# A change to a kernel

A Trainium2 kernel in Tile. Each change is traced through the code before it is run; then its result is given, and at the end why.

## The inputs

The reference program's inputs, by name, type and shape:

~~~text
x: float32 [1, 384, 384, 128]
L0_conv_norm_g: float32 [128]
L0_conv_norm_b: float32 [128]
L0_conv_Wl: float32 [128, 128]
L0_conv_bl: float32 [128]
L0_conv_Wlg: float32 [128, 128]
L0_conv_blg: float32 [128]
L0_conv_Wr: float32 [128, 128]
L0_conv_br: float32 [128]
L0_conv_Wrg: float32 [128, 128]
L0_conv_brg: float32 [128]
L0_conv_onorm_g: float32 [128]
L0_conv_onorm_b: float32 [128]
L0_conv_Wout: float32 [128, 128]
L0_conv_bout: float32 [128]
L0_conv_Wg: float32 [128, 128]
L0_conv_bg: float32 [128]
L1_conv_W_left: float32 [128, 128]
L1_conv_b_left: float32 [128]
L1_conv_W_right: float32 [128, 128]
L1_conv_b_right: float32 [128]
L1_conv_W_gate: float32 [128, 128]
L1_conv_b_gate: float32 [128]
L1_conv_W_eq: float32 [128, 128]
L1_conv_b_eq: float32 [128]
L1_conv_W_out: float32 [128, 128]
L1_conv_b_out: float32 [128]
L1_conv_ln_scale: float32 [128]
L1_conv_ln_bias: float32 [128]
~~~

## The kernel

This version passes the check below.

~~~python
from contextlib import ExitStack
import concourse.bass as bass
import concourse.tile as tile
from concourse import mybir
from concourse.masks import make_identity
from concourse._compat import with_exitstack
F32 = mybir.dt.float32
AF = mybir.ActivationFunctionType
ALU = mybir.AluOpType
PSUM = bass.MemoryType.PSUM
DRAM = bass.MemoryType.DRAM
P = 128
EPS = 1e-5
@with_exitstack
def triangle_then_gated_row_kernel(ctx: ExitStack, tc: tile.TileContext, a: dict, out: bass.AP):
    nc = tc.nc
    x = a["x"].rearrange("b i j c -> (b i) j c")
    y = out.rearrange("b i j c -> (b i) j c")
    N, _, C = x.shape
    H = a["L0_conv_Wl"].shape[1]
    assert C == P and H == P and N % P == 0
    NB = N // P
    G = 64
    NG = N // G
    XR = 16
    RG = 4
    cpool = ctx.enter_context(tc.tile_pool(name="const", bufs=1))
    dpool = ctx.enter_context(tc.tile_pool(name="scratch", bufs=1, space=DRAM))
    lr_d = dpool.tile([H, N, N, 2], F32, name="lr_d")
    core_d = dpool.tile([N, H, N], F32, name="core_d")
    def const(shape, name):
        return cpool.tile(shape, F32, tag=name, name=name)
    def load(dst, src):
        nc.sync.dma_start(out=dst, in_=src)
    def column(name):
        t = const([P, 1], "col_" + name)
        load(t, a[name].rearrange("(p o) -> p o", o=1))
        return t
    def matrix(name):
        t = const([P, P], "mat_" + name)
        load(t, a[name])
        return t
    ident = const([P, P], "ident")
    make_identity(nc, ident)
    avg = const([P, P], "avg")
    nc.vector.memset(avg, 1.0 / P)
    mhalf = const([P, XR], "mhalf")
    nc.vector.memset(mhalf, -0.5)
    wcat = const([P, 4 * H], "wcat")
    bcat = const([1, 4 * H], "bcat")
    for n, (w, b) in enumerate((("Wl", "bl"), ("Wr", "br"), ("Wlg", "blg"), ("Wrg", "brg"))):
        load(wcat[:, n * H:(n + 1) * H], a["L0_conv_" + w])
        load(bcat[:, n * H:(n + 1) * H], a["L0_conv_" + b].rearrange("(o h) -> o h", o=1))
    g0, b0 = column("L0_conv_norm_g"), column("L0_conv_norm_b")
    go, bo = column("L0_conv_onorm_g"), column("L0_conv_onorm_b")
    wout0, bout0 = matrix("L0_conv_Wout"), column("L0_conv_bout")
    wg0, bg0 = matrix("L0_conv_Wg"), column("L0_conv_bg")
    wleft, bleft = matrix("L1_conv_W_left"), column("L1_conv_b_left")
    weq, beq = matrix("L1_conv_W_eq"), column("L1_conv_b_eq")
    wright, bright = matrix("L1_conv_W_right"), column("L1_conv_b_right")
    wgate, bgate = matrix("L1_conv_W_gate"), column("L1_conv_b_gate")
    wout1, bout1 = matrix("L1_conv_W_out"), column("L1_conv_b_out")
    lns, lnb = const([P, C], "lns"), const([P, C], "lnb")
    load(lns, a["L1_conv_ln_scale"].partition_broadcast(P))
    load(lnb, a["L1_conv_ln_bias"].partition_broadcast(P))
    wz = const([P, 4 * H], "wz")
    wc = const([P, C], "wc")
    bz = const([P, 1], "bz")
    with tc.tile_pool(name="prep", bufs=1) as pp, tc.tile_pool(name="prep_ps", bufs=1, space=PSUM) as ps:
        d = pp.tile([P, 1], F32, name="d")
        nc.vector.tensor_sub(d, b0, g0)
        m1 = pp.tile([P, P], F32, name="m1")
        nc.vector.tensor_scalar(m1, avg, d, None, ALU.mult)
        p1 = ps.tile([P, 4 * H], F32, name="p1")
        nc.tensor.matmul(p1, lhsT=m1, rhs=wcat, start=True, stop=False)
        nc.tensor.matmul(p1, lhsT=avg[0:1, :], rhs=bcat, start=False, stop=True)
        nc.vector.scalar_tensor_tensor(wz, wcat, g0, p1, ALU.mult, ALU.add)
        m2 = pp.tile([P, P], F32, name="m2")
        nc.vector.tensor_scalar(m2, avg, go, -1.0, ALU.mult, ALU.mult)
        p2 = ps.tile([P, C], F32, name="p2")
        nc.tensor.matmul(p2, lhsT=m2, rhs=wout0, start=True, stop=True)
        nc.vector.scalar_tensor_tensor(wc, wout0, go, p2, ALU.mult, ALU.add)
        p3 = ps.tile([P, 1], F32, name="p3")
        nc.tensor.matmul(p3, lhsT=wout0, rhs=bo, start=True, stop=True)
        nc.vector.tensor_add(bz, p3, bout0)
        nc.vector.tensor_add(wleft, wleft, weq)
        nc.vector.tensor_add(bleft, bleft, beq)
        nc.vector.tensor_scalar(bright, bright, float(N), None, ALU.mult)
    with tc.tile_pool(name="p1x", bufs=3) as xp, tc.tile_pool(name="p1lr", bufs=2) as lrp, \
         tc.tile_pool(name="p1w", bufs=3) as wp, \
         tc.tile_pool(name="p1t", bufs=2, space=PSUM) as tps, \
         tc.tile_pool(name="p1p", bufs=3, space=PSUM) as pps:
        chunks = [(ig, kb, c) for ig in range(NG) for kb in range(NB) for c in range(G // XR)]
        NQ = XR // 4
        loaded, normed = {}, {}
        def load_chunk(n):
            if n < len(chunks):
                ig, kb, c = chunks[n]
                i0 = ig * G + c * XR
                xt = xp.tile([P, XR, C], F32, tag="xt", name="xt")
                load(xt, x[i0:i0 + XR, kb * P:(kb + 1) * P, :].rearrange("i k c -> k i c"))
                loaded[n] = xt
        lr = {}
        def stats(n, q):
            if q == 0:
                normed[n] = [wp.tile(s, F32, tag=t, name=t) for t, s in
                             (("st", [P, XR, 6]), ("mv", [P, XR, 2]), ("rs", [P, XR]))]
            st, mv, rs = normed[n]
            for r in range(4 * q, 4 * q + 4):
                nc.vector.bn_stats(st[:, r, :], loaded[n][:, r, :])
            for r in range(4 * q, 4 * q + 4):
                nc.vector.bn_aggr(mv[:, r, :], st[:, r, :])
            if q == NQ - 1:
                nc.gpsimd.tensor_scalar(rs, mv[:, :, 1], EPS, 1.0, ALU.add, ALU.mult)
                nc.gpsimd.tensor_tensor(rs, rs, mhalf[:, :XR], ALU.pow)
        def front(n, q):
            xt, (_, mv, rs) = loaded[n], normed[n]
            z = wp.tile([P, 4, C], F32, tag="z", name="z")
            pt = tps.tile([P, 4, P], F32, tag="pt", name="pt")
            for r in range(4):
                rr = 4 * q + r
                nc.vector.tensor_scalar(
                    z[:, r, :], xt[:, rr, :], mv[:, rr, 0:1], rs[:, rr:rr + 1], ALU.subtract, ALU.mult
                )
                nc.tensor.transpose(pt[:, r, :], z[:, r, :], ident)
            zt = wp.tile([P, 4, P], F32, tag="zt", name="zt")
            nc.scalar.activation(zt, pt, AF.Identity, bias=1.0)
            return zt
        def back(n, q, zt):
            ig, kb, c = chunks[n]
            if c == 0 and q == 0:
                lr[ig, kb] = lrp.tile([P, H, G, 2], F32, tag="lr", name="lr")
            t = lr[ig, kb]
            for h2 in range(2):
                pr = pps.tile([P, 2, 4 * H], F32, tag="pr", name="pr")
                for r in range(2):
                    nc.tensor.matmul(pr[:, r, :], lhsT=zt[:, 2 * h2 + r, :], rhs=wz, start=True, stop=True)
                sg = wp.tile([P, 2, 2 * H], F32, tag="sg", name="sg")
                nc.scalar.activation(sg, pr[:, :, 2 * H:], AF.Sigmoid)
                i0 = c * XR + 4 * q + 2 * h2
                nc.vector.tensor_tensor(
                    t[:, :, i0:i0 + 2, :].rearrange("k h i s -> k i s h"),
                    pr[:, :, :2 * H].rearrange("k i (s h) -> k i s h", s=2),
                    sg.rearrange("k i (s h) -> k i s h", s=2),
                    ALU.mult,
                )
            if c == G // XR - 1 and q == NQ - 1:
                nc.sync.dma_start(
                    out=lr_d[:, kb * P:(kb + 1) * P, ig * G:(ig + 1) * G, :].rearrange("h k i s -> k h (i s)"),
                    in_=lr.pop((ig, kb)).rearrange("k h i s -> k h (i s)"),
                )
        for n in range(3):
            load_chunk(n)
        steps = [(n, q) for n in range(len(chunks)) for q in range(NQ)]
        for k in range(NQ + 1):
            stats(*steps[k])
        zt = front(*steps[0])
        for k, (n, q) in enumerate(steps):
            ahead = front(*steps[k + 1]) if k + 1 < len(steps) else None
            back(n, q, zt)
            if k + NQ + 1 < len(steps):
                stats(*steps[k + NQ + 1])
            zt = ahead
            if q == NQ - 1:
                del loaded[n], normed[n]
                load_chunk(n + 3)
    with tc.tile_pool(name="p2in", bufs=4) as inp, tc.tile_pool(name="p2out", bufs=3) as op, \
         tc.tile_pool(name="p2ps", bufs=2, space=PSUM) as ps:
        loaded = {}
        def load_h(h):
            if h < H:
                t = inp.tile([P, NB, N, 2], F32, tag="lrh", name="lrh")
                load(t.rearrange("p b i s -> p b (i s)"), lr_d[h].rearrange("(b p) i s -> p b (i s)", p=P))
                loaded[h] = t
        for h in range(3):
            load_h(h)
        for h in range(H):
            load_h(h + 3)
            t = loaded.pop(h)
            pc = ps.tile([P, NB, 512], F32, tag="pc", name="pc")
            ct = op.tile([P, NB, N], F32, tag="ct", name="ct")
            for ib in range(NB):
                for kb in range(NB):
                    nc.tensor.matmul(
                        pc[:, ib, :N], lhsT=t[:, kb, ib * P:(ib + 1) * P, 0], rhs=t[:, kb, :, 1],
                        start=(kb == 0), stop=(kb == NB - 1),
                    )
                if ib % 2 == 0:
                    nc.vector.tensor_copy(ct[:, ib, :], pc[:, ib, :N])
                else:
                    nc.scalar.copy(ct[:, ib, :], pc[:, ib, :N])
            nc.sync.dma_start(out=core_d[:, h, :].rearrange("(b p) j -> p b j", p=P), in_=ct)
    with tc.tile_pool(name="p3in", bufs=3) as inp, tc.tile_pool(name="p3out", bufs=3) as op, \
         tc.tile_pool(name="p3w", bufs=3) as wp, tc.tile_pool(name="p3s", bufs=4) as sp, \
         tc.tile_pool(name="p3ps", bufs=4, space=PSUM) as ps, \
         tc.tile_pool(name="p3ps2", bufs=2, space=PSUM) as ps2:
        def bank(name):
            return ps.tile([P, 512], F32, tag="bank", name=name)
        def work(name):
            return wp.tile([P, N], F32, tag=name, name=name)
        cols = [slice(b * P, (b + 1) * P) for b in range(NB)]
        loaded, rows = {}, {}
        yts = {}
        def load_rows(i0):
            if i0 < N:
                xt = inp.tile([P, RG, NB, C], F32, tag="xt", name="xt")
                load(xt, x[i0:i0 + RG].rearrange("i (b p) c -> p i b c", p=P))
                ct = inp.tile([P, RG, N], F32, tag="ct", name="ct")
                load(ct, core_d[i0:i0 + RG].rearrange("i h j -> h i j"))
                loaded[i0] = xt, ct
        def block_stats(mv, src):
            st = sp.tile([P, NB, 6], F32, tag="st", name="st")
            for b in range(NB):
                nc.vector.bn_stats(st[:, b, :], src[:, cols[b]])
            for b in range(NB):
                nc.vector.bn_aggr(mv[:, b, :], st[:, b, :])
        def tick(t):
            r0, r1, r2, r3, r4 = (rows.get(t - d) for d in range(5))
            mv = sp.tile([P, 2, NB, 2], F32, tag="mv", name="mv")
            rs = sp.tile([P, 2, NB], F32, tag="rs", name="rs")
            if r1:
                pg = bank("pg")
                nc.tensor.matmul(pg[:, :N], lhsT=wg0, rhs=r1["xT"], start=True, stop=True)
                gT = work("gT")
                nc.scalar.activation(gT, pg[:, :N], AF.Sigmoid, bias=bg0)
            if r3:
                py = ps2.tile([P, 512], F32, tag="py", name="py")
                for s in cols:
                    nc.tensor.matmul(py[:, s], lhsT=r3["u"][:, s], rhs=r3["wo"], start=True, stop=False)
                    nc.tensor.matmul(
                        py[:, s], lhsT=r3["res"][:, s], rhs=ident, start=False, stop=True, is_transpose=True
                    )
                block_stats(mv[:, 1], py)
                r3.update(py=py, mv=mv, rs=rs)
            if r2:
                pl, pg2 = bank("pl"), bank("pg2")
                nc.tensor.matmul(pl[:, N:N + 1], lhsT=wright, rhs=r2["tot"], start=True, stop=True)
                nc.tensor.matmul(pg2[:, :N], lhsT=wgate, rhs=r2["x1T"], start=True, stop=True)
                nc.tensor.matmul(pl[:, :N], lhsT=wleft, rhs=r2["x1T"], start=True, stop=True)
                g2 = work("g2")
                nc.scalar.activation(g2, pg2[:, :N], AF.Sigmoid, bias=bgate)
                rsum = sp.tile([P, 1], F32, tag="rsum", name="rsum")
                nc.vector.tensor_add(rsum, pl[:, N:N + 1], bright)
                wo = wp.tile([P, C], F32, tag="wo", name="wo")
                nc.gpsimd.tensor_scalar(wo, wout1, rsum, 1.0, ALU.mult, ALU.mult)
                res = work("res")
                nc.vector.tensor_scalar(res, r2["x1T"], bout1, None, ALU.add)
                u = work("u")
                nc.vector.scalar_tensor_tensor(u, pl[:, :N], bleft, g2, ALU.add, ALU.mult)
                r2.update(u=u, wo=wo, res=res)
            if r0:
                pxt, pcn = bank("pxt"), bank("pcn")
                pr = ps2.tile([P, 512], F32, tag="pr", name="pr")
                for b, s in enumerate(cols):
                    nc.tensor.transpose(pcn[:, s], r0["c"][:, s], ident)
                for b, s in enumerate(cols):
                    nc.tensor.transpose(pxt[:, s], r0["x"][:, b, :], ident)
                for s in cols:
                    nc.tensor.matmul(pr[:, s], lhsT=r0["c"][:, s], rhs=wc, start=True, stop=True)
                xT = work("xT")
                sums = sp.tile([P, 2], F32, tag="sums", name="sums")
                nc.scalar.activation(xT, pxt[:, :N], AF.Identity, accum_out=sums[:, 0:1])
                block_stats(mv[:, 0], pcn)
                r0.update(xT=xT, sums=sums, pr=pr, rs0=rs)
            lo, hi = (0 if r0 else 1), (2 if r3 else 1)
            if lo < hi:
                nc.gpsimd.tensor_scalar(rs[:, lo:hi], mv[:, lo:hi, :, 1], EPS, 1.0, ALU.add, ALU.mult)
                nc.gpsimd.tensor_tensor(
                    rs[:, lo:hi], rs[:, lo:hi], mhalf[:, :(hi - lo) * NB].rearrange("p (a b) -> p a b", b=NB), ALU.pow
                )
            if r1:
                v = work("v")
                pvt = bank("pvt")
                for b, s in enumerate(cols):
                    nc.scalar.activation(v[:, s], r1["pr"][:, s], AF.Identity, scale=r1["rs0"][:, 0, b:b + 1])
                    nc.tensor.transpose(pvt[:, s], v[:, s], ident)
                gz, x1T = work("gz"), work("x1T")
                tot = sp.tile([P, 1], F32, tag="tot", name="tot")
                nc.vector.scalar_tensor_tensor(
                    gz, pvt[:, :N], bz, gT, ALU.add, ALU.mult, accum_out=r1["sums"][:, 1:2]
                )
                nc.vector.tensor_add(x1T, gz, r1["xT"])
                nc.vector.tensor_add(tot, r1["sums"][:, 0:1], r1["sums"][:, 1:2])
                r1.update(x1T=x1T, tot=tot)
            if r4:
                mv4, rs4, yt = r4["mv"][:, 1], r4["rs"][:, 1], r4["y"]
                nm = sp.tile([P, NB], F32, tag="nm", name="nm")
                nc.vector.scalar_tensor_tensor(nm, mv4[:, :, 0], -1.0, rs4, ALU.mult, ALU.mult)
                for b, s in enumerate(cols):
                    nc.scalar.activation(
                        yt[:, b, :], r4["py"][:, s], AF.Identity, bias=nm[:, b:b + 1], scale=rs4[:, b:b + 1]
                    )
                nc.gpsimd.tensor_tensor(yt, yt, lns.unsqueeze(1).to_broadcast([P, NB, C]), ALU.mult)
                nc.gpsimd.tensor_tensor(yt, yt, lnb.unsqueeze(1).to_broadcast([P, NB, C]), ALU.add)
        load_rows(0)
        load_rows(RG)
        for t in range(N + 4):
            if t < N:
                r = t % RG
                if r == 0:
                    load_rows(t + 2 * RG)
                    xt, ct = loaded.pop(t)
                    yt = op.tile([P, RG, NB, C], F32, tag="yt", name="yt")
                    yts[t] = yt
                rows[t] = {"x": xt[:, r], "c": ct[:, r], "y": yt[:, r]}
            tick(t)
            done = t - 4
            rows.pop(done, None)
            if done >= 0 and done % RG == RG - 1:
                i0 = done - RG + 1
                nc.sync.dma_start(out=y[i0:i0 + RG].rearrange("i (b p) c -> p i b c", p=P), in_=yts.pop(i0))
_INS = [
    "x",
    "L0_conv_norm_g", "L0_conv_norm_b", "L0_conv_Wl", "L0_conv_bl", "L0_conv_Wlg", "L0_conv_blg",
    "L0_conv_Wr", "L0_conv_br", "L0_conv_Wrg", "L0_conv_brg", "L0_conv_onorm_g", "L0_conv_onorm_b",
    "L0_conv_Wout", "L0_conv_bout", "L0_conv_Wg", "L0_conv_bg",
    "L1_conv_W_left", "L1_conv_b_left", "L1_conv_W_right", "L1_conv_b_right", "L1_conv_W_gate",
    "L1_conv_b_gate", "L1_conv_W_eq", "L1_conv_b_eq", "L1_conv_W_out", "L1_conv_b_out",
    "L1_conv_ln_scale", "L1_conv_ln_bias",
]
def kernel(**inputs):
    import numpy as np
    import concourse.bacc as bacc
    from concourse.bass_utils import run_bass_kernel_spmd
    nc = bacc.Bacc("TRN2", target_bir_lowering=False, num_devices=1)
    arrays, aps = {}, {}
    for name in _INS:
        v = np.ascontiguousarray(inputs[name])
        arrays[f"in_{name}_dram"] = v
        aps[name] = nc.dram_tensor(f"in_{name}_dram", v.shape, mybir.dt.from_np(v.dtype), kind="ExternalInput").ap()
    out = nc.dram_tensor("out_0_dram", inputs["x"].shape, F32, kind="ExternalOutput").ap()
    with tile.TileContext(nc, schedule_with_timeline_sim=True) as tc:
        triangle_then_gated_row_kernel(tc, aps, out)
    r = run_bass_kernel_spmd(nc, [arrays], core_ids=[0])
    return r.results[0]["out_0_dram"]
~~~

## The check

Each version is built for the chip and then run in the instruction-level simulator with its race detector on. The run must end, and the outputs must be finite and agree with the reference within bounds. A version can fail by a data race, a semaphore race, a deadlock, NaN or inf, wrong values, a read of memory that it has not written, or a refusal by the build. The simulator fills memory that was never written with NaN and refuses most reads of bytes that still belong to an earlier tile. Tile gives a tile its slot at its first write; tiles of one tag take their slots in the order in which the code first writes them, while other ready work may be reordered; a deadlock over slots is found when the kernel is built. The race detector takes semaphore waits and drains, with what follows from them, as order. Queue order serves between TensorE's matmuls and transposes, except in the row-tile case below; on another engine it does not order a compute instruction's write after an earlier compute instruction's read, whatever the distance. It also counts as data races, when nothing orders them, two engines on one PSUM bank and 32-partition quadrant, reads included; two matmuls from different row tiles of one tiling mode into one bank and quadrant; and two Pool instructions in which different Q7 cores both read or both write the same 16 partitions, the cores being counted from each operand's start partition. A wait on an engine's compute instruction covers its earlier compute instructions. Most reads of SBUF or PSUM bytes last written under another tensor's name are refused, padding included.

## Change 1, to the kernel above

~~~diff
--- before.py
+++ after.py
@@ -48,9 +48,18 @@
     nc.vector.memset(mhalf, -0.5)
     wcat = const([P, 4 * H], "wcat")
     bcat = const([1, 4 * H], "bcat")
-    for n, (w, b) in enumerate((("Wl", "bl"), ("Wr", "br"), ("Wlg", "blg"), ("Wrg", "brg"))):
-        load(wcat[:, n * H:(n + 1) * H], a["L0_conv_" + w])
-        load(bcat[:, n * H:(n + 1) * H], a["L0_conv_" + b].rearrange("(o h) -> o h", o=1))
+    with tc.tile_pool(name="stage", bufs=1) as stp:
+        wst = stp.tile([P, 4 * H], F32, name="wst")
+        bst = stp.tile([1, 4 * H], F32, name="bst")
+        for n, (w, b) in enumerate((("Wl", "bl"), ("Wr", "br"), ("Wlg", "blg"), ("Wrg", "brg"))):
+            load(wst[:, n * H:(n + 1) * H], a["L0_conv_" + w])
+            load(bst[:, n * H:(n + 1) * H], a["L0_conv_" + b].rearrange("(o h) -> o h", o=1))
+        for t, st in ((wcat, wst), (bcat, bst)):
+            for g in range(2):
+                nc.vector.tensor_copy(
+                    t[:, g * 2 * H:(g + 1) * 2 * H].rearrange("p (h s) -> p s h", s=2),
+                    st[:, g * 2 * H:(g + 1) * 2 * H].rearrange("p (s h) -> p s h", s=2),
+                )
     g0, b0 = column("L0_conv_norm_g"), column("L0_conv_norm_b")
     go, bo = column("L0_conv_onorm_g"), column("L0_conv_onorm_b")
     wout0, bout0 = matrix("L0_conv_Wout"), column("L0_conv_bout")
@@ -90,22 +99,23 @@
          tc.tile_pool(name="p1w", bufs=3) as wp, \
          tc.tile_pool(name="p1t", bufs=2, space=PSUM) as tps, \
          tc.tile_pool(name="p1p", bufs=3, space=PSUM) as pps:
-        chunks = [(ig, kb, c) for ig in range(NG) for kb in range(NB) for c in range(G // XR)]
+        chunks = [(kb, ig, c) for kb in range(NB) for ig in range(NG) for c in range(G // XR)]
         NQ = XR // 4
+        HS = H // NQ
         loaded, normed = {}, {}
         def load_chunk(n):
             if n < len(chunks):
-                ig, kb, c = chunks[n]
+                kb, ig, c = chunks[n]
                 i0 = ig * G + c * XR
                 xt = xp.tile([P, XR, C], F32, tag="xt", name="xt")
                 load(xt, x[i0:i0 + XR, kb * P:(kb + 1) * P, :].rearrange("i k c -> k i c"))
                 loaded[n] = xt
-        lr = {}
+        lr, full = {}, []
         def stats(n, q):
             if q == 0:
                 normed[n] = [wp.tile(s, F32, tag=t, name=t) for t, s in
-                             (("st", [P, XR, 6]), ("mv", [P, XR, 2]), ("rs", [P, XR]))]
-            st, mv, rs = normed[n]
+                             (("st", [P, XR, 6]), ("mv", [P, XR, 2]), ("rs", [P, XR]), ("sh", [P, XR]))]
+            st, mv, rs, sh = normed[n]
             for r in range(4 * q, 4 * q + 4):
                 nc.vector.bn_stats(st[:, r, :], loaded[n][:, r, :])
             for r in range(4 * q, 4 * q + 4):
@@ -113,21 +123,34 @@
             if q == NQ - 1:
                 nc.gpsimd.tensor_scalar(rs, mv[:, :, 1], EPS, 1.0, ALU.add, ALU.mult)
                 nc.gpsimd.tensor_tensor(rs, rs, mhalf[:, :XR], ALU.pow)
-        def front(n, q):
-            xt, (_, mv, rs) = loaded[n], normed[n]
+                nc.gpsimd.tensor_tensor(sh, mv[:, :, 0], rs, ALU.mult)
+                nc.gpsimd.tensor_scalar(sh, sh, -1.0, 1.0, ALU.mult, ALU.add)
+        def scale(n, q):
+            xt, (_, _, rs, sh) = loaded[n], normed[n]
             z = wp.tile([P, 4, C], F32, tag="z", name="z")
+            for r in range(4):
+                rr = 4 * q + r
+                nc.gpsimd.tensor_scalar(
+                    z[:, r, :], xt[:, rr, :], rs[:, rr:rr + 1], sh[:, rr:rr + 1], ALU.mult, ALU.add
+                )
+            return z
+        def front(z):
             pt = tps.tile([P, 4, P], F32, tag="pt", name="pt")
             for r in range(4):
-                rr = 4 * q + r
-                nc.vector.tensor_scalar(
-                    z[:, r, :], xt[:, rr, :], mv[:, rr, 0:1], rs[:, rr:rr + 1], ALU.subtract, ALU.mult
-                )
                 nc.tensor.transpose(pt[:, r, :], z[:, r, :], ident)
             zt = wp.tile([P, 4, P], F32, tag="zt", name="zt")
-            nc.scalar.activation(zt, pt, AF.Identity, bias=1.0)
+            nc.scalar.copy(zt, pt)
             return zt
+        def store_slice():
+            if full:
+                kb, ig, hs, t = full.pop(0)
+                nc.sync.dma_start(
+                    out=lr_d[hs:hs + HS, kb * P:(kb + 1) * P, ig * G:(ig + 1) * G, :].rearrange(
+                        "h k i s -> k h (i s)"),
+                    in_=t[:, hs:hs + HS].rearrange("k h i s -> k h (i s)"),
+                )
         def back(n, q, zt):
-            ig, kb, c = chunks[n]
+            kb, ig, c = chunks[n]
             if c == 0 and q == 0:
                 lr[ig, kb] = lrp.tile([P, H, G, 2], F32, tag="lr", name="lr")
             t = lr[ig, kb]
@@ -139,31 +162,35 @@
                 nc.scalar.activation(sg, pr[:, :, 2 * H:], AF.Sigmoid)
                 i0 = c * XR + 4 * q + 2 * h2
                 nc.vector.tensor_tensor(
-                    t[:, :, i0:i0 + 2, :].rearrange("k h i s -> k i s h"),
-                    pr[:, :, :2 * H].rearrange("k i (s h) -> k i s h", s=2),
-                    sg.rearrange("k i (s h) -> k i s h", s=2),
+                    t[:, :, i0:i0 + 2, :],
+                    pr[:, :, :2 * H].rearrange("k i (h s) -> k h i s", s=2),
+                    sg.rearrange("k i (h s) -> k h i s", s=2),
                     ALU.mult,
                 )
             if c == G // XR - 1 and q == NQ - 1:
-                nc.sync.dma_start(
-                    out=lr_d[:, kb * P:(kb + 1) * P, ig * G:(ig + 1) * G, :].rearrange("h k i s -> k h (i s)"),
-                    in_=lr.pop((ig, kb)).rearrange("k h i s -> k h (i s)"),
-                )
+                full.extend((kb, ig, hs, t) for hs in range(0, H, HS))
         for n in range(3):
             load_chunk(n)
         steps = [(n, q) for n in range(len(chunks)) for q in range(NQ)]
-        for k in range(NQ + 1):
+        for k in range(NQ):
             stats(*steps[k])
-        zt = front(*steps[0])
+        zs = {k: scale(*steps[k]) for k in range(2)}
+        zt = front(zs.pop(0))
         for k, (n, q) in enumerate(steps):
-            ahead = front(*steps[k + 1]) if k + 1 < len(steps) else None
+            if k + 2 < len(steps):
+                zs[k + 2] = scale(*steps[k + 2])
+            ahead = front(zs.pop(k + 1)) if k + 1 < len(steps) else None
             back(n, q, zt)
-            if k + NQ + 1 < len(steps):
-                stats(*steps[k + NQ + 1])
+            if k + NQ < len(steps):
+                stats(*steps[k + NQ])
             zt = ahead
             if q == NQ - 1:
                 del loaded[n], normed[n]
                 load_chunk(n + 3)
+            elif q == 0:
+                store_slice()
+        while full:
+            store_slice()
     with tc.tile_pool(name="p2in", bufs=4) as inp, tc.tile_pool(name="p2out", bufs=3) as op, \
          tc.tile_pool(name="p2ps", bufs=2, space=PSUM) as ps:
         loaded = {}
~~~

### Trace

**Step 1. Hunks in order.**
- Setup: new pool `stage` with `wst` [128, 512] and `bst` [1, 512]. Eight loads go there, then VectorE copies write `wcat` and `bcat` with columns interleaved.
- `chunks` becomes (kb, ig, c). `HS = H // NQ` = 32. `full` is a list of pending stores.
- `stats` gains tile `sh` [128, 16], tag `sh`, in `p1w` (3 bufs), and two more GpSimd instructions.
- `scale` is new: GpSimd writes `z` from `xt`, `rs`, `sh`. `front` takes `z`, transposes into `pt`, and copies with no bias.
- `store_slice` sends 32 rows of h per DMA, in place of one DMA per `lr` tile.
- `back`: the multiply runs in order k h i s over interleaved columns.
- Driver: the prologue traces `NQ` stats instead of `NQ + 1`, `scale` runs two steps ahead, and stats use offset `NQ` instead of `NQ + 1`.

**Step 2. Staging and interleave.** For g=0, `t[:, 0:256]` seen as (h s) takes column 2h+s from staged column s·128+h. That gives Wl at s=0 and Wr at s=1. For g=1 the same holds for Wlg and Wrg. Both copies together cover columns 0..511 of `wcat` and of `bcat`, so `p1` and `wz` read only written bytes. `bst` has one partition, as has `bcat`. The copies carry the same tile names as their loads, and Tile derives the waits from the tile accesses. Closed.

**Step 3. Does the algebra still hold?** Formerly z = (x − mean)·rs, and the activation added 1.0. Now `sh` = −mean·rs + 1 and z = x·rs + sh = (x − mean)·rs + 1. `wz` wants the shifted value: the P partitions of `p1` times the 1 supply the bias. `nc.scalar.copy(zt, pt)` adds nothing, so the 1 is counted once. Values agree.

**Step 4. The multiply in `back`.** Output `t[:, :, i0:i0 + 2, :]` is [128, 128, 2, 2]. Input `pr[:, :, :2 * H]` split (h s) gives h step 2, i step 512, s step 1, shape [128, 128, 2, 2]. `sg` has h step 2, i step 256. Shapes match, with three free dims each as before. There is one PSUM tensor input (`pr`), with `sg` in SBUF, and the Trainium skill's PSUM page allows VectorE one. s=0 lands left, s=1 right, as phase 2 reads them.

**Step 5. GpSimd operands.** `z`, `xt`, `rs`, `sh` are all SBUF, and the two pointer scalars are both F32. No PSUM operand is involved. All start at partition 0, so each Q7 core stays on its own 16 partitions.

**Step 6. Is every `rs` and `sh` written before `scale` reads it?** The writers sit under `if q == NQ - 1:` in `stats`, so chunk n's `rs` and `sh` are first written at stats of steps[4n+3]. The reader `scale(n, q)` uses `rs[:, rr:rr + 1]` and `sh[:, rr:rr + 1]` for any q, including q=0. Run by hand:

- Prologue: `for k in range(NQ)` traces stats on steps 0..3. Chunk 0's `rs` and `sh` are written. `scale` on steps 0 and 1 reads chunk 0: fine.
- k=0: scale(step 2), chunk 0, fine. Then stats(step 4) = (1, 0), which makes `normed[1]`; its bn_stats and bn_aggr cover rows 0..3.
- k=1: scale(step 3), chunk 0, fine. Then stats(step 5) = (1, 1).
- k=2: `zs[k + 2] = scale(*steps[k + 2])` is scale(step 4) = (1, 0). Stats traced so far reach step 5. The writer of chunk 1's `rs` and `sh` is stats(step 7) = (1, 3).
- That writer is traced only at k=3, since k + NQ = 7.

So at k=2 the read of `rs[:, 0:1]` and `sh[:, 0:1]` for chunk 1 stands in the code before any write of either tile.

**Step 7. Check against the old offsets.** Before, at step k, stats had been traced up to k+4 when `front(k+1)` ran. For q=0 that front needs its chunk's last step, (k+1)+3 = k+4: exactly enough. Now stats reach k+3, while `scale(k+2)` with q=0 needs k+5. It is short by two steps. With q=1 it needs k+4, still short by one. With q=2 it needs k+3, met.

At k=3, scale(step 5) = (1, 1) comes before stats(step 7) in the body, so it reads unwritten tiles too. At k=4, scale(step 6) comes after the write.

**Step 8. Middle and end.** For chunk 2, scale(step 8) is traced at k=6 and stats(step 11) at k=7: the same gap. Every chunk from 1 to the last repeats it. N ≥ 128 gives at least 2·1·4 = 8 chunks, so the path is always taken.

**Step 9. Can scheduling rescue the order?** Tile takes dependencies from the order in which instructions are traced. A later write of `rs` is a write after that read, never its source. `rs` and `sh` for chunk 1 are new tiles whose slots are given at first write, so the read has neither data nor a slot behind it. With 3 buffers, chunk 1's bytes have not even held an earlier `rs`. No line fills them.

**Step 10. Remaining places.**
- `lr`: group g ends at chunk 4g+3. Its four slices leave at q=0 of chunks 4g+4..4g+7, before the tile of group g+2 is first written at chunk 4g+8. Two buffers suffice, and `while full` drains the tail.
- Slices 0, 32, 64, 96 of `HS` 32 cover H.
- `xt`: `load_chunk(n + 3)` follows the last read of chunk n.
- `z`: scale(k+2) reuses the slot of z(k−1), whose transposes were traced earlier.
- PSUM: `pt` 2 banks plus `pr` 3·2 banks gives 8, unchanged.
- SBUF growth is small: `sh` adds 3 small slots and `stage` is closed before phase 1.

**Step 11. Weighing.** One fault is certain on every schedule: at k=2, `scale` reads chunk 1's `rs` and `sh` before `stats(1, 3)` writes them. Everything else traced closes. The expected first failure is a refused read of never-written tile memory, whether noticed when the read is traced or when simulated. A build refusal, a slot deadlock or a NaN report would be other faces of the same read, but less likely ones.

Verdict before the run: it reads memory that it has not written, or goes out of bounds (chance of passing: 3 in 100).

### Result

The version read memory that it had not written, or went out of bounds.

~~~text
RuntimeError: Attempt to read data for sbuf tensor rs_266 (id: 56) accessed memory that's uninitialized
~~~

## Trying a fix

Steps 6 and 7 found this fault. The message's `rs_266` is an `rs` tile that `scale` reads before `stats` writes it; 266 and id 56 only identify the tensor. A repair must trace `stats` through k+5 before `scale(*steps[k + 2])`, so the offset becomes `NQ + 2`.

~~~diff
--- before.py
+++ after.py
@@ -173,5 +173,5 @@
             load_chunk(n)
         steps = [(n, q) for n in range(len(chunks)) for q in range(NQ)]
-        for k in range(NQ):
+        for k in range(NQ + 2):
             stats(*steps[k])
         zs = {k: scale(*steps[k]) for k in range(2)}
@@ -182,6 +182,6 @@
             ahead = front(zs.pop(k + 1)) if k + 1 < len(steps) else None
             back(n, q, zt)
-            if k + NQ < len(steps):
-                stats(*steps[k + NQ])
+            if k + NQ + 2 < len(steps):
+                stats(*steps[k + NQ + 2])
             zt = ahead
             if q == NQ - 1:
~~~

At k=4n+2, `scale` of chunk n+1 now follows stats step 4n+7, which writes its `rs` and `sh`. At k=4n+3, stats reach step 4n+9 in chunk n+2, already loaded. Three chunks of `xt`, `mv`, `rs` and `sh` fit the three buffers, since chunk n is last scaled at k=4n+1. No space is added. The remaining risk is a hidden fault in the staging copies, the `stage` pool or the sliced stores. Chance of passing: 88 in 100.

The patched version passed the check.

The run confirms that a lead of `NQ + 2` puts every writer of `rs` and `sh` before its reader; the patched version was not run on a chip. The patch cures the fault and keeps the change except for its shorter lead of `stats`, which becomes one step longer than in the kernel above, with two more `stats` calls in the prologue than change 1 had before the first `scale`. The other place is the lead of `scale`: one step ahead would need only `NQ + 1`, but gives up half of its lead.

## Why change 1 failed

Tile takes dependencies from trace order, so a producer has to be traced before its consumer. In the passing kernel the lead of `NQ + 1` met exactly what `front` of the next step needed. A chip would be harmed too: nothing places the statistics in those bytes before GpSimd scales with them, so `z` takes whatever they hold. This follows from the code; no chip run was made.

The trace in hindsight. The forecast before the first run was right, and steps 6 and 7 decided it. The result settles the form of the failure left open in step 11: the simulator refused an uninitialized read, and the build did not refuse it. The patched version changes only the lead of `stats` and passes, so steps 2 to 5 and the `lr`, `z`, `xt` and PSUM checks of step 10 agree with a passing simulator run.

To carry over. When a software-pipelined loop moves a consumer earlier or shortens the producer's lead, find the last step of the group that really writes the operand and compare its trace position with the group's first read, prologue included.
